# A change to a kernel

A Trainium2 kernel in raw Bass. Each change is traced through the code before it is run; then its result is given, and at the end why.

## The inputs

The reference program's inputs, by name, type and shape:

~~~text
L0_attn_x: float32 [8, 256, 256]
L0_attn_Wq: float32 [256, 2048]
L0_attn_bq: float32 [2048]
L0_attn_Wk: float32 [256, 2048]
L0_attn_bk: float32 [2048]
L0_attn_Wv: float32 [256, 2048]
L0_attn_bv: float32 [2048]
L0_attn_Wo: float32 [2048, 256]
L0_attn_bo: float32 [256]
L0_ffn_router: float32 [256, 8]
L0_ffn_w_up_gate: float32 [8, 256, 352]
L0_ffn_w_down: float32 [8, 176, 256]
L0_ffn_shared_w_up_gate: float32 [256, 1408]
L0_ffn_shared_w_down: float32 [704, 256]
~~~

## The kernel

This version passes the check below. Parts that the changes do not touch are left out, as marked.

~~~python
from contextlib import ExitStack
import concourse.bass as bass
from concourse import mybir
P = 128
F32 = mybir.dt.float32
F32R = mybir.dt.float32r
BF16 = mybir.dt.bfloat16
U32 = mybir.dt.uint32
ALU = mybir.AluOpType
ACT = mybir.ActivationFunctionType
AX_X = mybir.AxisListType.X
LN_EPS = 1e-5
MASKED = -3.0e38
CHUNK = 512
CT = CHUNK // P
CAP_FACTOR = 1.25
TOP_K = 2
D_HEAD = 128
class Split:
    def __init__(self, ctx, nc, name, shape):
        self.hi = ctx.enter_context(nc.sbuf_tensor(name + "_hi", shape, F32R))
        self.lo = ctx.enter_context(nc.sbuf_tensor(name + "_lo", shape, F32R))
def matmul3(nc, out, stationary, moving, first, last, **kw):
    (s_hi, s_lo), (m_hi, m_lo) = stationary, moving
    nc.tensor.matmul(out, s_hi, m_hi, start=first, stop=False, **kw)
    nc.tensor.matmul(out, s_hi, m_lo, start=False, stop=False, **kw)
    return nc.tensor.matmul(out, s_lo, m_hi, start=False, stop=last, **kw)
def pair(split, *at):
    return split.hi[at], split.lo[at]
def sub_rounded(eng, out_lo, full, hi):
    return eng.tensor_tensor(out_lo, full, hi.bitcast(F32), ALU.subtract)
# ... lines 32 to 34 left out
def hold(eng, sem, value):
    eng.wait_ge(sem, value)
    eng.nop(nofuse=True)
class Consts:
    def __init__(self, ctx, nc, n_experts):
        sb = lambda name, shape, dt: ctx.enter_context(nc.sbuf_tensor(name, shape, dt))
        self.ident = sb("ident", [P, P], F32)
        self.ident_bf = sb("ident_bf", [P, P], BF16)
        self.before = sb("before", [P, P], BF16)
# ... lines 44 to 49 left out
    def build(self, pool, sem):
        E = self.expert_id.shape[1]
# ... lines 52 to 83 left out
class LayerNorm:
    def __init__(self, ctx, sems, nc, tag, D):
        sb = lambda name, shape: ctx.enter_context(nc.sbuf_tensor(tag + name, shape, F32))
# ... lines 87 to 91 left out
        sem = lambda name: sems.new(tag + name)
# ... lines 93 to 99 left out
    def vector(self, dve, X, c, u):
# ... lines 101 to 108 left out
        dve.tensor_scalar(self.var_eps[:], self.mean_var[:, :, 1], LN_EPS, None,
                          ALU.add).then_inc(self.s_step, 1)
# ... lines 111 to 120 left out
    def transpose(self, nc, pe, consts, ps, c, u):
        pe.wait_ge(self.s_xn, c + 1)
        for k in range(self.KD):
            for a in range(CT):
                at = (4 + 2 * u + k) * CHUNK + a * P
                ins = nc.tensor.transpose(ps[:, at:at + P], self.xn[u][:, a, k * P:(k + 1) * P], consts.ident[:])
            ins.then_inc(self.s_tp, 1)
    def split_hi(self, nc, act, XT, ps, c, u):
        for k in range(self.KD):
            act.wait_ge(self.s_tp, 1 + 2 * c + k + 1)
            b = (4 + 2 * u + k) * CHUNK
            nc.scalar.activation(XT.hi[:, k, bass.ds(c * CHUNK, CHUNK)], ps[:, b:b + CHUNK], ACT.Copy).then_inc(self.s_hi, 1)
    def split_lo(self, nc, dve, XT, ps, c, u):
        for k in range(self.KD):
            dve.wait_ge(self.s_hi, 2 * c + k + 1)
            b = (4 + 2 * u + k) * CHUNK
            cols = bass.ds(c * CHUNK, CHUNK)
            sub_rounded(nc.vector, XT.lo[:, k, cols], ps[:, b:b + CHUNK], XT.hi[:, k, cols]).then_inc(self.s_lo, 1)
def ffn_block(sems, nc, tag, ps, C, X, w, x_in, out, xbuf, ybuf, fill_xbuf):
    D, E = w["router"].shape
    I = w["w_down"].shape[1]
    J = w["shared_w_down"].shape[0]
# ... lines 143 to 145 left out
    KD = D // P
# ... lines 147 to 153 left out
    HALF = CAP // 2
    NOSLOT = 4 * E * CAP
    UPS = 2 * NJ - 1
    with ExitStack() as ctx:
        sb = lambda name, shape, dt=F32: ctx.enter_context(nc.sbuf_tensor(tag + name, shape, dt))
        sem = lambda name: sems.new(tag + name)
        ln = LayerNorm(ctx, sems, nc, tag, D)
# ... lines 161 to 223 left out
        s_exp, s_cw = sem("gap_exp"), sem("combine_w")
# ... lines 225 to 228 left out
        bank = lambda b, n=CHUNK, p=P: ps[0:p, b * CHUNK:b * CHUNK + n]
# ... lines 230 to 245 left out
        def act_silu(act, n):
            for q in range(NJ):
# ... lines 248 to 250 left out
                nc.scalar.activation(SG[0:m, q % 2, :], bank(2 * (q % 2), p=m), ACT.Silu).then_inc(s_sg, 1)
# ... lines 252 to 271 left out
        def pe_down(pe, n):
            pe.wait_ge(s_hlo, 1 + NJ * (n + 1))
            pe.wait_ge(s_hhi, 1 + NJ * (n + 1))
            for a in range(CT):
                pe.wait_ge(s_y, 1 + CT * n + max(a - 1, 0))
                o = bank(4 + a % 2, D)
                for q in range(NJ):
                    m = jrows(q)
                    cols = slice(q * CHUNK + a * P, q * CHUNK + (a + 1) * P)
# ... lines 281 to 283 left out
        def dve_y(dve, n, c):
            for a in range(CT):
                dve.wait_ge(s_dn, 1 + CT * n + a + 1)
                x = X[:, bass.ds(c * CT + a, 1), :]
                nc.vector.scalar_tensor_tensor(out=x, in0=bank(4 + a % 2, D),
                                               scalar=0.5, in1=x, op0=ALU.mult, op1=ALU.add).then_inc(s_y, 1)
        block = ctx.enter_context(nc.Block())
        @block.sync
        def _(sp):
# ... lines 293 to 299 left out
            for k in range(KD):
                for z in range(2):
                    src = w["shared_w_up_gate"][k * P:(k + 1) * P, z * J:(z + 1) * J]
                    sp.dma_start(raw_up[:, k, 0:2 * P * JF].rearrange("p (j z n) -> p j z n", z=2, n=P)[:, :, z, :],
                                 src[:, 0:P * JF].rearrange("p (j n) -> p j n", n=P)).then_inc(s_wu_raw, 16)
                    sp.dma_start(raw_up[:, k, 2 * P * JF + z * JR:2 * P * JF + (z + 1) * JR],
                                 src[:, P * JF:J]).then_inc(s_wu_raw, 16)
# ... lines 307 to 309 left out
            if fill_xbuf:
# ... lines 311 to 313 left out
                for z in range(2):
                    sp.dma_start(xbuf[z * half * P:(z + 1) * half * P, :].rearrange("(p r) d -> p r d", p=P),
                                 C.zeros[:, None, :].broadcast_to([P, half, D])).then_inc(s_fill, 16)
            def load_up(e):
                src = w["w_up_gate"][bass.ds(e, 1), :, :].rearrange("a (k p) n -> p (a k) n", p=P)
                for dst, at, n in ((0, 0, P), (P, I, P), (2 * P, P, IR), (2 * P + 64, I + P, IR)):
                    sp.dma_start(raw_wu[:, :, dst:dst + n], src[:, :, at:at + n]).then_inc(s_ewu, 16)
            def load_down(e):
                src = w["w_down"][bass.ds(e, 1), :, :].rearrange("a i d -> (a i) d")
                sp.dma_start(raw_wd[:, 0, :], src[0:P, :]).then_inc(s_ewd, 16)
                sp.dma_start(raw_wd[0:IR, 1, :], src[P:I, :]).then_inc(s_ewd, 16)
            def load_rows(e):
                sp.dma_start(XE[:], xbuf[bass.ds(e * CAP, CAP), :].rearrange("(s p) d -> p s d", p=P)).then_inc(s_xe, 16)
            def store_rows(e):
                sp.wait_ge(s_eo, 1 + ST * (e + 1))
                sp.dma_start(ybuf[bass.ds(e * CAP, CAP), :].rearrange("(s p) d -> p s d", p=P), OE[:]).then_inc(s_ybuf, 16)
# ... lines 330 to 359 left out
        def _(pool):
# ... lines 361 to 385 left out
            def expert(e):
                for z in range(4):
# ... lines 388 to 391 left out
                    cols = slice((z // 2) * HALF, (z // 2 + 1) * HALF)
                    nc.gpsimd.tensor_copy(EH[0][z % 2][0:m, cols], HF[0:m, z % 2, 0:HALF]).then_inc(s_ehhi, 1)
# ... lines 394 to 398 left out
            def gather(j, r):
# ... lines 400 to 403 left out
                nc.gpsimd.tensor_copy(GS[:, s, :], GIX[:, bass.ds(c, 1), r % CT::CT]).then_inc(s_gix, 1)
# ... lines 405 to 419 left out
        def _(act):
# ... lines 421 to 429 left out
            with act.Fori(0, NCH // 2) as i:
                for u in range(2):
                    ln.split_hi(nc, act, XT, ps, 2 * i + u, u)
                for u in range(2):
                    act.wait_ge(s_ltp, 2 * i + u + 1)
                    nc.scalar.activation(LT[:, u, :], bank(4 + u, p=64), ACT.Copy).then_inc(s_lt, 1)
                act_silu(act, i)
            act.wait_ge(s_slot, 1 + 5 * NCH)
            nc.scalar.activation(GAP[:], GAP[:], ACT.Exp).then_inc(s_exp, 1)
# ... lines 439 to 446 left out
            def rows(e):
                for g, (s0, ns) in enumerate(TG):
                    act.wait_ge(s_etp, 3 * e + g + 1)
                    src = bank(4 + g, ns * D).rearrange("p (s k t) -> p k s t", k=KD, t=P)
                    dst = XET.hi[:, :, s0 * P:(s0 + ns) * P].rearrange("p k (s t) -> p k s t", t=P)
                    split_hi(dst, src).then_inc(s_ext_hi, 1)
            def silus(e):
                for z in range(4):
# ... lines 455 to 457 left out
                    nc.scalar.activation(SG[0:m, z % 2, 0:HALF], bank((0, 2, 3, 1)[z], HALF, m), ACT.Silu).then_inc(s_esg, 1)
            def outs(e):
                act.wait_ge(s_oe_free, 1 + e)
                for s in range(ST):
                    act.wait_ge(s_edn, 1 + ST * e + s + 1)
                    nc.scalar.activation(OE[:, s, :], bank(7 - 4 * (s % 2), D), ACT.Copy).then_inc(s_eo, 1)
# ... lines 464 to 477 left out
        def _(dve):
# ... lines 479 to 486 left out
            sub_rounded(nc.vector, RT[:, :, 32:32 + E], raw_r[:], RT[:, :, 0:E]).then_inc(s_rt, 1)
            dve.wait_ge(s_su_hi, KD)
            for k in range(KD):
                sub_rounded(nc.vector, SU.lo[:, k, :], raw_up[:, k, :], SU.hi[:, k, :]).then_inc(s_su_lo, 1)
            dve.wait_ge(s_sd_hi, 2)
            sub_rounded(nc.vector, SD.lo[:, 0:JF, :], raw_dn[:, 0:JF, :], SD.hi[:, 0:JF, :]).then_inc(s_sd_lo, 1)
            sub_rounded(nc.vector, SD.lo[0:JR, JF, :], raw_dn[0:JR, JF, :], SD.hi[0:JR, JF, :]).then_inc(s_sd_lo, 1)
            if x_in is not None:
                dve.wait_ge(s_x, 16 * NCH)
            def rank(c, u):
# ... lines 497 to 516 left out
                nc.vector.tensor_tensor(M[u][:], OH[u][:, 0:CT, :], OH[u][:, CT:2 * CT, :], ALU.add).then_inc(s_chosen, 1)
                dve.wait_ge(s_chosen, c + 1)
                nc.vector.tensor_reduce(MS[:], M[u][:].rearrange("p a e -> p e a"), AX_X, ALU.add).then_inc(s_rank, 1)
            def slots(c, u):
# ... lines 521 to 526 left out
                nc.vector.tensor_reduce(PK[:], POS[:], AX_X, ALU.add).then_inc(s_slot, 1)
# ... lines 528 to 530 left out
                nc.vector.scalar_tensor_tensor(out=SLOT[:], in0=PK[:], scalar=float(CAP - 1), in1=BASE[u][:],
                                               op0=ALU.min, op1=ALU.add).then_inc(s_slot, 1)
                dve.wait_ge(s_slot, 1 + 5 * c + 3)
                nc.vector.tensor_copy(GIX[:, bass.ds(c, 1), :], SLOT[:]).then_inc(s_slot, 1)
                nc.vector.tensor_tensor(SCI[u][:], SLOT[:], OVER[:], ALU.add).then_inc(s_slot, 1)
            with dve.Fori(0, NCH // 2) as i:
# ... lines 537 to 542 left out
                for u in range(2):
                    rank(2 * i + u, u)
                    if u == 0:
                        dve.wait_ge(s_rank, 6 * (2 * i) + 6)
                        dve.wait_ge(s_pos, 1 + 2 * i)
                        nc.vector.tensor_tensor(CARRY[1][:], CARRY[0][:], MS[:], ALU.add).then_inc(s_carry, 1)
# ... lines 549 to 555 left out
                nc.vector.tensor_tensor(CARRY[0][:], CARRY[1][:], MS[:], ALU.add).then_inc(s_carry, 1)
# ... lines 557 to 559 left out
            dve.wait_ge(s_exp, 1)
            nc.vector.tensor_scalar(inv, gap, 1.0, None, ALU.add).then_inc(s_cw, 1)
            dve.wait_ge(s_cw, 1)
            nc.vector.reciprocal(inv, inv).then_inc(s_cw, 1)
# ... lines 564 to 571 left out
            def weights_up(e):
                dve.wait_ge(s_ewu_hi, e + 1)
                sub_rounded(nc.vector, WU.lo[:], raw_wu[:], WU.hi[:]).then_inc(s_ewu_lo, 1)
            def weights_down(e):
                dve.wait_ge(s_ewd_hi, e + 1)
                sub_rounded(nc.vector, WD.lo[:], raw_wd[:], WD.hi[:]).then_inc(s_ewd_lo, 1)
            def rows(e):
                for g, (s0, ns) in enumerate(TG):
                    dve.wait_ge(s_ext_hi, 3 * e + g + 1)
                    for k in range(KD):
                        src = bank(4 + g, ns * D).rearrange("p (s k t) -> p k s t", k=KD, t=P)[:, k]
                        cols = slice(s0 * P, (s0 + ns) * P)
                        hi = XET.hi[:, k, cols].rearrange("p (s t) -> p s t", t=P)
                        ins = sub_rounded(nc.vector, XET.lo[:, k, cols].rearrange("p (s t) -> p s t", t=P), src, hi)
                    ins.then_inc(s_ext_lo, 1)
            def prod(e, z):
# ... lines 588 to 593 left out
                nc.vector.tensor_tensor(HF[0:m, z % 2, 0:HALF], SG[0:m, z % 2, 0:HALF],
                                        ps[p0:p0 + m, b * CHUNK:b * CHUNK + HALF], ALU.mult).then_inc(s_eprod, 1)
            def h_lo(e, z):
                m = P if z % 2 == 0 else IR
                cols = slice((z // 2) * HALF, (z // 2 + 1) * HALF)
                dve.wait_ge(s_ehhi, 1 + 4 * e + z + 1)
                sub_rounded(nc.vector, EH[1][z % 2][0:m, cols], HF[0:m, z % 2, 0:HALF],
                            EH[0][z % 2][0:m, cols]).then_inc(s_ehlo, 1)
# ... lines 602 to 616 left out
            def combine(j, r):
                t, s = (NT // 2) * j + r, r % 4
                c = (NCH // 2) * j + r // CT
                x = X[:, bass.ds(t, 1), :]
                dve.wait_ge(s_gat[s], 32 * (2 * j + r // 4 + 1))
                dve.wait_ge(s_y, 1 + CT * (NCH // 2 + j))
                for k in range(TOP_K):
                    dve.wait_ge(s_comb, 1 + 2 * t + k)
                    nc.vector.scalar_tensor_tensor(out=x, in0=G[:, s, k, :], scalar=CW[:, bass.ds(c, 1), k * CT + r % CT],
                                                   in1=x, op0=ALU.mult, op1=ALU.add).then_inc(s_comb, 1)
# ... lines 627 to 639 left out
        def _(pe):
# ... lines 641 to 644 left out
            with pe.Fori(0, NCH // 2) as i:
                pe.wait_ge(s_y, 1 + CT * i)
                ln.transpose(nc, pe, C, ps, 2 * i, 0)
                pe.wait_ge(s_slot, 1 + 5 * 2 * i)
                ln.transpose(nc, pe, C, ps, 2 * i + 1, 1)
                for u in range(2):
                    c = 2 * i + u
                    pe.wait_ge(ln.s_lo, 2 * c + 2)
                    for k in range(KD):
                        for z, m in enumerate((XT.hi, XT.lo)):
                            ins = nc.tensor.matmul(bank(4 + u, p=64), RT[:, k, :], m[:, k, bass.ds(c * CHUNK, CHUNK)],
                                                   start=(k == 0 and z == 0), stop=(k == KD - 1 and z == 1))
                    ins.then_inc(s_ltp, 1)
                for u in range(2):
                    pe.wait_ge(s_lt, 2 * i + u + 1)
                    for a in range(CT):
                        at = 6 * CHUNK + (u * CT + a) * E
                        ins = nc.tensor.matmul(ps[:, at:at + E], LT[:, u, a * P:(a + 1) * P], C.fold[:], start=True, stop=True)
# ... lines 663 to 665 left out
                for u in range(2):
# ... lines 667 to 669 left out
                    for a in range(CT):
                        at = 7 * CHUNK + (u * CT + a) * E
                        o = ps[:, at:at + E]
                        nc.tensor.matmul(o, C.before[:], M[u][:, a, :], start=True, stop=False)
                        for b in range(a):
                            nc.tensor.matmul(o, C.ones[:], M[u][:, b, :], start=False, stop=False)
                        ins = nc.tensor.matmul(o, C.ones[:], CARRY[u][:], start=False, stop=True)
# ... lines 677 to 679 left out
            def transposes(e):
                pe.wait_ge(s_xe, 16 * (e + 1))
                pe.wait_ge(s_ext_lo, 1 + 3 * e)
                for g, (s0, ns) in enumerate(TG):
                    for s in range(ns):
                        for k in range(KD):
                            at = (4 + g) * CHUNK + s * D + k * P
                            ins = nc.tensor.transpose(ps[:, at:at + P], XE[:, s0 + s, k * P:(k + 1) * P], C.ident[:])
                    ins.then_inc(s_etp, 1)
            def up(e):
                pe.wait_ge(s_ewu_lo, e + 1)
                pe.wait_ge(s_ext_lo, 1 + 3 * e + 3)
                for z, (col, m, b) in enumerate([(0, P, 0), (P, P, 1), (2 * P, 64 + IR, 2),
# ... lines 693 to 697 left out
                    for k in range(KD):
                        ins = matmul3(nc, bank(b, HALF, m), pair(WU, slice(None), k, slice(col, col + m)),
                                      pair(XET, slice(None), k, slice(h * HALF, (h + 1) * HALF)), k == 0, k == KD - 1)
                    ins.then_inc(s_eup, 1)
            def down(e):
                pe.wait_ge(s_ewd_lo, e + 1)
                pe.wait_ge(s_ehlo, 1 + 4 * e + 4)
                for s in range(ST):
                    pe.wait_ge(s_eo, 1 + ST * e + max(s - 1, 0))
                    o = bank(7 - 4 * (s % 2), D)
                    for i, m in enumerate((P, IR)):
                        ins = matmul3(nc, o, (EH[0][i][0:m, s * P:(s + 1) * P], EH[1][i][0:m, s * P:(s + 1) * P]),
                                      pair(WD, slice(0, m), i), i == 0, i == 1)
# ... lines 711 to 725 left out
def attention_block(sems, nc, tag, ps, C, X, io):
    T, D = X.shape[1] * P, X.shape[2]
    HD = io["L0_attn_Wq"].shape[1]
    NB, S = io["L0_attn_x"].shape[0:2]
    NH = HD // D_HEAD
    KD = D // P
    HG = 4
    NG = NH // HG
    NPAIR = NB // 2
    NIT = NG * NPAIR
    GW = HG * D_HEAD
    NCH = T // CHUNK
    SCALE = 1.0 / float(D_HEAD) ** 0.5
    assert 2 * S == CHUNK == GW and S == 2 * P and KD == 2 and NCH == NPAIR and D == 2 * P
    with ExitStack() as ctx:
        sb = lambda name, shape, dt=F32: ctx.enter_context(nc.sbuf_tensor(tag + name, shape, dt))
        sem = lambda name: sems.new(tag + name)
        ln = LayerNorm(ctx, sems, nc, tag, D)
        XT = Split(ctx, nc, tag + "xT", [P, KD, T])
        XV = Split(ctx, nc, tag + "xT_pair", [P, KD, CHUNK])
        RK = sb("raw_k", [P, HG, KD, D_HEAD])
# ... lines 747 to 749 left out
        WQ = Split(ctx, nc, tag + "wq", [P, KD, HD])
        WK = Split(ctx, nc, tag + "wk", [P, HG, KD, D_HEAD])
        WV = Split(ctx, nc, tag + "wv", [P, KD, GW])
        WO = Split(ctx, nc, tag + "wo", [P, HG, D])
        BIAS = sb("bias", [P, 3, NH])
        BROW = sb("bias_rows", [3 * NH, P])
        BO = sb("bo", [P, D])
        Q = Split(ctx, nc, tag + "q", [P, 2, HG * S])
# ... lines 758 to 770 stand in the diff
        s_wq_hi, s_wq_lo = sem("wq_hi"), sem("wq_lo")
        s_rv, s_ro = sem("raw_v_in"), sem("raw_o_in")
        s_wk, s_wv, s_wo = sem("wk"), sem("wv"), sem("wo")
        s_bo = sem("bo_added")
        s_xv = sem("xv_in")
        s_sc = sem("scores")
        s_mx, s_nm = sem("max"), sem("neg_max")
        s_exp = sem("exp")
        s_rs = sem("rsum")
# ... lines 780 to 802 stand in the diff
        @block.sync
        def _(sp):
            def load_k(g, j):
                sp.dma_start(RK[:, j, :, :], io["L0_attn_Wk"][:, bass.ds(g * GW + j * D_HEAD, D_HEAD)]
                             .rearrange("(k p) n -> p k n", p=P)).then_inc(s_rk[j], 16)
            def load_v(g):
                sp.dma_start(RV[:], io["L0_attn_Wv"][:, bass.ds(g * GW, GW)]
                             .rearrange("(k p) n -> p k n", p=P)).then_inc(s_rv, 16)
            def load_o(g):
                sp.dma_start(RO[:], io["L0_attn_Wo"][bass.ds(g * GW, GW), :]
                             .rearrange("(h p) n -> p h n", p=P)).then_inc(s_ro, 16)
            def load_pair(p):
                cols = bass.ds(p * CHUNK, CHUNK)
                for to, at in ((XV.hi, XT.hi), (XV.lo, XT.lo)):
                    sp.dma_start(to[:].bitcast(F32), at[:, :, cols].bitcast(F32)).then_inc(s_xv, 16)
            def load_q(r):
                sp.dma_start(RQ[:, r % 2, :, :], io["L0_attn_Wq"][:, r * QC * P:(r + 1) * QC * P]
# ... lines 820 to 826 left out
            for z, name in enumerate(("L0_attn_bq", "L0_attn_bk", "L0_attn_bv")):
                sp.dma_start(BROW[z * NH:(z + 1) * NH, :], io[name].rearrange("(h p) -> h p", p=P)).then_inc(s_bias, 16)
            sp.dma_start(BO[:], io["L0_attn_bo"][None, :].broadcast_to([P, D])).then_inc(s_bias, 16)
            for r in range(2, NQ):
                sp.wait_ge(s_wq_lo, r - 1)
                load_q(r)
            sp.wait_ge(ln.s_lo, 2)
            sp.wait_ge(ln.s_hi, 2)
# ... lines 835 to 841 stand in the diff
                sp.wait_ge(s_wk, 2 * HG * (g + 1))
                for j in range(HG):
                    load_k(g + 1, j)
                sp.wait_ge(s_wv, 2 * (g + 1))
                load_v(g + 1)
                pairs(g, NPAIR)
                sp.wait_ge(s_wo, 2 * HG * (g + 1))
                load_o(g + 1)
            pairs(NG - 1, NPAIR - 1)
            sp.wait_ge(s_xv, 32 * NIT)
        @block.gpsimd
        def _(pool):
            def split(dst_hi, dst_lo, raw, sem, count):
                nc.gpsimd.tensor_copy(dst_hi, raw).then_inc(sem, 1)
                pool.wait_ge(sem, count + 1)
                sub_rounded(nc.gpsimd, dst_lo, raw, dst_hi).then_inc(sem, 1)
            def split_k(g, j):
                hold(pool, s_rk[j], 16 * (g + 1))
                split(WK.hi[:, j], WK.lo[:, j], RK[:, j], s_wk, 2 * (HG * g + j))
            def split_v(g):
                hold(pool, s_rv, 16 * (g + 1))
                split(WV.hi[:], WV.lo[:], RV[:], s_wv, 2 * g)
# ... lines 864 to 874 stand in the diff
                    ln.pool(nc.gpsimd, C, 2 * i + u)
                if i == 0:
                    for j in range(HG):
                        split_k(0, j)
                    split_v(0)
                for u in range(2):
                    c = 2 * i + u
                    pool.wait_ge(s_bias, 64)
                    pool.wait_ge(ln.s_xn, c + 1)
                    x = X[:, c * CT:(c + 1) * CT, :]
                    nc.gpsimd.tensor_tensor(x, x, BO[:, None, :].broadcast_to([P, CT, D]), ALU.add).then_inc(s_bo, 1)
            split_o(0, 0)
# ... lines 887 to 902 stand in the diff
                            split_v(g + 1)
                        if j == HG - 1:
                            pool.wait_ge(s_eh, HG + n - 2)
                            split_o(g + 1, 0)
            with pool.Fori(0, NG - 1) as g:
# ... lines 908 to 910 left out
        def _(act):
            for i in range(NCH // 2):
                for r in range(i * NQ // 2, (i + 1) * NQ // 2):
                    act.wait_ge(s_wq_in[r % 2], 16 * (r // 2 + 1))
                    cols = slice(r * QC * P, (r + 1) * QC * P)
                    nc.scalar.activation(WQ.hi[:, :, cols], RQ[:, r % 2, :, :], ACT.Copy).then_inc(s_wq_hi, 1)
                for u in range(2):
                    ln.split_hi(nc, act, XT, ps, 2 * i + u, u)
            act.wait_ge(s_bcol, 1)
            def weightsT(n):
# ... lines 921 to 973 stand in the diff
                for u in range(2):
                    if i:
                        dve.wait_ge(ln.s_tp, 1 + 4 * i)
                    ln.vector(nc.vector, X, 2 * i + u, u)
                for u in range(2):
                    ln.split_lo(nc, dve, XT, ps, 2 * i + u, u)
                for r in range(i * NQ // 2, (i + 1) * NQ // 2):
                    cols = slice(r * QC * P, (r + 1) * QC * P)
                    dve.wait_ge(s_wq_hi, r + 1)
# ... lines 983 to 989 stand in the diff
                    dve.wait_ge(s_pt_hi, 2 * n + b + 1)
                    sub_rounded(nc.vector, PT.lo[:, b, :], bank(TB[b], 3 * P), PT.hi[:, b, :]).then_inc(s_pt_lo, 1)
            def maxes(n):
                dve.wait_ge(s_sc, n + 1)
                nc.vector.tensor_reduce(MX[:], ps[:, 0:2 * CHUNK].rearrange("p (b n) -> p b n", b=2)[:, :, 0:3 * P]
                                        .rearrange("p b (t s) -> p b t s", s=P), AX_X, ALU.max).then_inc(s_mx, 1)
                dve.wait_ge(s_mx, 2 * n + 1)
# ... lines 997 to 1084 stand in the diff
                    for t in range(2):
                        at = SB[b] * CHUNK + t * P
                        o, width = ps[:, at:at + (t + 1) * P], (t + 1) * P
                        matmul3(nc, o, q(t), k(t), True, False)
                        ins = nc.tensor.matmul(o[:, width - P:width], C.ident_bf[:], C.causal[:], start=False, stop=True)
                ins.then_inc(s_sc, 1)
            def keys(m, b, j, p):
# ... lines 1092 to 1102 stand in the diff
                    if r >= 2:
                        pe.wait_ge(s_qf, NQ * it + r - 1)
# ... lines 1105 to 1111 stand in the diff
                            ins = matmul3(nc, o, pair(WQ, slice(None), k, slice(col, col + P)), moving,
# ... lines 1113 to 1156 stand in the diff
                        else:
# ... lines 1158 to 1191 stand in the diff
    w = {k: io["L0_ffn_" + k] for k in ("router", "w_up_gate", "w_down", "shared_w_up_gate", "shared_w_down")}
    E = w["router"].shape[1]
    CAP = -(-int(T * TOP_K * CAP_FACTOR) // E)
    o = out.rearrange("b t d -> (b t) d")
    xbuf = nc.dram_tensor("expert_in", (E * CAP, D), F32, kind="Internal").ap()
    ybuf = nc.dram_tensor("expert_out", (E * CAP, D), F32, kind="Internal").ap()
    with ExitStack() as ctx:
        ps = ctx.enter_context(nc.psum_tensor("ps", [P, 8 * CHUNK], F32))
        X = ctx.enter_context(nc.sbuf_tensor("x", [P, T // P, D], F32))
        C = Consts(ctx, nc, E)
        first_sems = Sems(nc)
        ffn_block(first_sems, nc, "f1_", ps, C, X, w, x, None, xbuf, ybuf, True)
        first_sems.clear()
        attention_block(Sems(nc), nc, "at_", ps, C, X, io)
        ffn_block(Sems(nc), nc, "f2_", ps, C, X, w, None, o, xbuf, ybuf, False)
# ... lines 1207 to 1209 left out
def kernel(**inputs):
# ... lines 1211 to 1216 left out
    for name in _INS:
        a = _np.ascontiguousarray(inputs[name])
        arrays["in_" + name] = a
        io[name] = nc.dram_tensor("in_" + name, a.shape, _mybir.dt.from_np(a.dtype), kind="ExternalInput").ap()
# ... lines 1221 to 1224 left out
~~~

## The check

Each version is built for the chip and then run in the instruction-level simulator with its race detector on. The run must end, and the outputs must be finite and agree with the reference within bounds. A version can fail by a data race, a semaphore race, a deadlock, NaN or inf, wrong values, a read of memory that it has not written, or a refusal by the build. The simulator fills memory that was never written with NaN and refuses most reads of bytes that still belong to an earlier tile.

## Change 1, to the kernel above

~~~diff
--- before.py
+++ after.py
@@ -758,13 +758,13 @@
         QF = sb("q_full", [P, 2, CHUNK])
         K = Split(ctx, nc, tag + "k", [P, CHUNK])
         V = Split(ctx, nc, tag + "v", [P, CT, GW])
-        PR = sb("weights", [P, 2, 3 * P])
+        PR = sb("weights", [P, 2, 2, 3 * P])
         PT = Split(ctx, nc, tag + "weightsT", [P, 2, 3 * P])
-        O = Split(ctx, nc, tag + "headT", [P, 2, CHUNK])
+        O = Split(ctx, nc, tag + "headT", [P, CHUNK])
         MX = sb("max", [P, 2, 3])
         NM = sb("neg_max", [P, 2, 2])
         SUM = sb("sum", [P, 2, 2])
-        RS = sb("rsum", [P, 2, 2])
+        RS = sb("rsum", [P, 2, 2, 2])
         s_bias, s_bt, s_bcol = sem("bias_in"), sem("biasT_psum"), sem("bias_cols")
         s_rk = [sem(f"raw_k_in{j}") for j in range(HG)]
         s_wq_in = [sem(f"wq_in{u}") for u in range(2)]
@@ -780,23 +780,27 @@
         s_norm = sem("norm")
         s_pt = sem("weightsT_psum")
         s_pt_hi, s_pt_lo = sem("weightsT_hi"), sem("weightsT_lo")
-        s_o, s_o_hi, s_o_lo = sem("head_psum"), sem("head_hi"), sem("head_lo")
         s_pr, s_pr_hi, s_pr_lo = sem("proj_psum"), sem("proj_hi"), sem("proj_lo")
         s_qf = sem("q_full")
         s_eh = sem("out_steps")
         s_ya = sem("y_added")
         bank = lambda b, n=CHUNK: ps[:, b * CHUNK:b * CHUNK + n]
-        SB, OB, YB, PB = (0, 1), 3, 4, 6
-        TB = (2, 0)
+        SB, TB, YB, PB = (0, 1), (2, 3), 4, 6
         QB = HD // D_HEAD
         QT = S // QB
         NQ = QB * 2 * HG * QT // CHUNK
         QC = QB // NQ
-        NPR = HG + CT + NQ
-        M0 = 1 + NQ
-        assert NPR % 2 == 0
-        def tile_of(it, j):
-            return M0 + NPR * it + (CT + j if j else 0)
+        NPR = 2 * HG + CT + NQ
+        assert NPR % 2 == 0 and HG == CT == NQ == 4
+        def key_tile(it, j, first=False):
+            return NQ + NPR * it + (0, 2 + CT, 4 + CT, 6 + CT)[j] + (first and j == 0)
+        def query_tile(it):
+            return 1 if isinstance(it, int) and it == 0 else NPR * it - 1
+        def head_tile(it, j, last=False):
+            return NQ + NPR * it + (1, 3 + CT, 5 + CT, 7 + CT + NQ)[j] - ((1 + NQ) * (last and j == HG - 1))
+        def value_tile(it):
+            return NQ + NPR * it + 2
+        bank_of = lambda m: PB + m % 2
         q_full = lambda r: QF[:, r % 2, :].rearrange("p (c b i) -> p c b i", c=QC, b=2)
         q_cols = lambda q, r: q[:].rearrange("p b (i c) -> p c b i", c=QB)[:, r * QC:(r + 1) * QC]
         block = ctx.enter_context(nc.Block())
@@ -835,7 +839,7 @@
             load_pair(0)
             def pairs(g, n):
                 with sp.Fori(0, n) as p:
-                    sp.wait_ge(s_pr, M0 + NPR * (NPAIR * g + p) + 1 + CT)
+                    sp.wait_ge(s_pr, value_tile(NPAIR * g + p) + CT)
                     sp.wait_ge(ln.s_lo, 2 * NCH)
                     load_pair((p + 1) % NPAIR)
             with sp.Fori(0, NG - 1) as g:
@@ -864,11 +868,11 @@
             def split_o(g, j):
                 hold(pool, s_ro, 16 * (g + 1))
                 split(WO.hi[:, j], WO.lo[:, j], RO[:, j], s_wo, 2 * (HG * g + j))
-            def norms(n):
+            def norms(n, u):
                 for b in range(2):
                     hold(pool, s_rs, 2 * n + b + 1)
                     for t, cols in enumerate((slice(0, P), slice(P, 3 * P))):
-                        nc.gpsimd.tensor_scalar(PR[:, b, cols], PR[:, b, cols], RS[:, b, t:t + 1], None,
+                        nc.gpsimd.tensor_scalar(PR[:, u, b, cols], PR[:, u, b, cols], RS[:, u, b, t:t + 1], None,
                                                 ALU.mult).then_inc(s_norm, 1)
             for i in range(NCH // 2):
                 for u in range(2):
@@ -887,16 +891,16 @@
             def group(g, last):
                 n0 = HG * NPAIR * g
                 for j in range(HG):
-                    norms(n0 + j)
+                    norms(n0 + j, j % 2)
                     if j:
                         pool.wait_ge(s_eh, HG + n0 + j - HG + 1)
                         split_o(g, j)
                 with pool.Fori(1, NPAIR - 1) as p:
                     for j in range(HG):
-                        norms(n0 + HG * p + j)
+                        norms(n0 + HG * p + j, j % 2)
                 for j in range(HG):
                     n = n0 + HG * (NPAIR - 1) + j
-                    norms(n)
+                    norms(n, j % 2)
                     if not last:
                         split_k(g + 1, j)
                         if j == 1:
@@ -921,53 +925,55 @@
                 for b in range(2):
                     act.wait_ge(s_pt, 2 * n + b + 1)
                     nc.scalar.activation(PT.hi[:, b, :], bank(TB[b], 3 * P), ACT.Copy).then_inc(s_pt_hi, 1)
-            def exps(n):
+            def exps(n, u):
+                if not (isinstance(n, int) and n < 2):
+                    act.wait_ge(s_pt, 2 * n - 2)
                 hold(act, s_nm, n + 1)
                 for b in range(2):
                     for t, cols in enumerate((slice(0, P), slice(P, 3 * P))):
                         src = bank(SB[b], 3 * P)[:, cols]
-                        nc.scalar.activation(PR[:, b, cols], src, ACT.Exp, bias=NM[:, b, t:t + 1], scale=SCALE,
+                        nc.scalar.activation(PR[:, u, b, cols], src, ACT.Exp, bias=NM[:, b, t:t + 1], scale=SCALE,
                                              accum_out=SUM[:, b, t:t + 1]).then_inc(s_exp, 1)
             def keys(m, b, h):
                 hold(act, s_pr, m + 1)
-                nc.scalar.activation(K.hi[:], bank(PB + b), ACT.Identity,
-                                     bias=BIAS[:, 1, bass.ds(h, 1)]).then_inc(s_pr_hi, 1)
+                nc.scalar.activation(K.hi[:], bank(b), ACT.Identity, bias=BIAS[:, 1, bass.ds(h, 1)]).then_inc(s_pr_hi, 1)
             def queries(it):
                 for r in range(NQ):
                     act.wait_ge(s_qf, NQ * it + r + 1)
                     nc.scalar.activation(q_cols(Q.hi, r), q_full(r), ACT.Copy).then_inc(s_pr_hi, 1)
-            def heads(n, h, u):
-                if not (isinstance(n, int) and n < 2):
-                    act.wait_ge(s_eh, HG + n - 1)
-                hold(act, s_o, n + 1)
-                nc.scalar.activation(O.hi[:, u, :], bank(OB), ACT.Identity, bias=BIAS[:, 2, bass.ds(h, 1)]).then_inc(s_o_hi, 1)
-            def values(m, b):
+            def head(m, b, h):
+                hold(act, s_pr, m + 1)
+                nc.scalar.activation(O.hi[:], bank(b), ACT.Identity, bias=BIAS[:, 2, bass.ds(h, 1)]).then_inc(s_pr_hi, 1)
+            def values(it):
                 for a in range(CT):
-                    act.wait_ge(s_pr, m + a + 1)
-                    nc.scalar.activation(V.hi[:, a, :], bank(PB + (b + a) % 2), ACT.Copy).then_inc(s_pr_hi, 1)
+                    act.wait_ge(s_pr, value_tile(it) + a + 1)
+                    nc.scalar.activation(V.hi[:, a, :], bank(bank_of(value_tile(0) + a)), ACT.Copy).then_inc(s_pr_hi, 1)
             def steps(it, first, last):
+                g = it // NPAIR
                 for j in range(HG):
-                    n, m, b = HG * it + j, tile_of(it, j), tile_of(0, j) % 2
-                    g = it // NPAIR
+                    n = HG * it + j
                     if not (first and j == 0):
                         weightsT(n - 1)
-                    exps(n)
+                    exps(n, j % 2)
                     if not (last and j == HG - 1):
-                        keys(m, b, g * HG + j + 1 if j < HG - 1 else ((it + 1) // NPAIR) * HG)
-                    if not last and j == HG - 1:
-                        queries(it + 1)
+                        keys(key_tile(it, j, first), bank_of(key_tile(0, j, first)),
+                             g * HG + j + 1 if j < HG - 1 else ((it + 1) // NPAIR) * HG)
+                        if j == HG - 1:
+                            queries(it + 1)
                     if not (first and j == 0):
-                        heads(n - 1, g * HG + j - 1 if j else ((it - 1) // NPAIR) * HG + HG - 1, (j - 1) % 2)
+                        head(head_tile(it, j, last), bank_of(head_tile(0, j, last)),
+                             g * HG + j - 1 if j else ((it - 1) // NPAIR) * HG + HG - 1)
                     if j == 0:
-                        values(m + 1, b + 1)
-            keys(0, 0, 0)
+                        values(it)
+            keys(0, bank_of(0), 0)
             queries(0)
             steps(0, True, False)
             with act.Fori(1, NIT - 1) as it:
                 steps(it, False, False)
             steps(NIT - 1, False, True)
             weightsT(HG * NIT - 1)
-            heads(HG * NIT - 1, NH - 1, (HG - 1) % 2)
+            m = head_tile(NIT - 1, HG - 1, True) + 1
+            head(m, bank_of(m), NH - 1)
         @block.vector
         def _(dve):
             for i in range(NCH // 2):
@@ -983,7 +989,7 @@
                     sub_rounded(nc.vector, WQ.lo[:, :, cols], RQ[:, r % 2, :, :],
                                 WQ.hi[:, :, cols]).then_inc(s_wq_lo, 1)
             dve.wait_ge(s_bt, 1)
-            nc.vector.tensor_copy(BIAS[:].rearrange("p z h -> p (z h)"), bank(OB, 3 * NH)).then_inc(s_bcol, 1)
+            nc.vector.tensor_copy(BIAS[:].rearrange("p z h -> p (z h)"), bank(TB[0], 3 * NH)).then_inc(s_bcol, 1)
             dve.wait_ge(s_bcol, 1)
             def weightsT(n):
                 for b in range(2):
@@ -997,88 +1003,88 @@
                 nc.vector.tensor_tensor(MX[:, :, 1], MX[:, :, 1], MX[:, :, 2], ALU.max).then_inc(s_mx, 1)
                 dve.wait_ge(s_mx, 2 * n + 2)
                 nc.vector.tensor_scalar(NM[:], MX[:, :, 0:2], -SCALE, None, ALU.mult).then_inc(s_nm, 1)
-            def sums(n):
+            def sums(n, u):
                 for b in range(2):
                     dve.wait_ge(s_exp, 4 * n + 2 * b + 2)
-                    nc.vector.reciprocal(RS[:, b, :], SUM[:, b, :]).then_inc(s_rs, 1)
-            def biased_lo(lo, src, bias, hi, sem):
-                nc.vector.scalar_tensor_tensor(out=lo, in0=src, scalar=bias, in1=hi.bitcast(F32),
-                                               op0=ALU.add, op1=ALU.subtract).then_inc(sem, 1)
-            def keys(m, b, h):
+                    nc.vector.reciprocal(RS[:, u, b, :], SUM[:, b, :]).then_inc(s_rs, 1)
+            def biased_lo(m, lo, b, bias, hi):
                 dve.wait_ge(s_pr_hi, m + 1)
-                biased_lo(K.lo[:], bank(PB + b), BIAS[:, 1, bass.ds(h, 1)], K.hi[:], s_pr_lo)
-            def query_bias(m, b, r):
+                nc.vector.scalar_tensor_tensor(out=lo, in0=bank(b), scalar=bias, in1=hi.bitcast(F32),
+                                               op0=ALU.add, op1=ALU.subtract).then_inc(s_pr_lo, 1)
+            def query_bias(it, r):
+                m = query_tile(it) + r
                 dve.wait_ge(s_pr, m + 1)
-                if not (isinstance(m, int) and m == 1):
+                if not (isinstance(it, int) and it == 0 and r == 0):
                     dve.wait_ge(s_pr_lo, m - 1)
                 nc.vector.tensor_tensor(QF[:, r % 2, :].rearrange("p (c t) -> p c t", c=QC),
-                                        bank(PB + b).rearrange("p (c t) -> p c t", c=QC),
+                                        bank(bank_of(query_tile(0) + r)).rearrange("p (c t) -> p c t", c=QC),
                                         BIAS[:, 0, r * QC:(r + 1) * QC, None].broadcast_to([P, QC, CHUNK // QC]),
                                         ALU.add).then_inc(s_qf, 1)
-            def query_lo(m, r):
-                dve.wait_ge(s_pr_hi, m + 1)
-                sub_rounded(nc.vector, q_cols(Q.lo, r), q_full(r), q_cols(Q.hi, r)).then_inc(s_pr_lo, 1)
             def queries(it):
-                m, b = 1 + NPR * it, 1
-                query_bias(m, b, 0)
+                query_bias(it, 0)
                 for r in range(NQ):
                     if r < NQ - 1:
-                        query_bias(m + r + 1, (b + r + 1) % 2, r + 1)
-                    query_lo(m + r, r)
-            def heads(n, h, u):
-                dve.wait_ge(s_o_hi, n + 1)
-                biased_lo(O.lo[:, u, :], bank(OB), BIAS[:, 2, bass.ds(h, 1)], O.hi[:, u, :], s_o_lo)
-            def values(m, b):
+                        query_bias(it, r + 1)
+                    dve.wait_ge(s_pr_hi, query_tile(it) + r + 1)
+                    sub_rounded(nc.vector, q_cols(Q.lo, r), q_full(r), q_cols(Q.hi, r)).then_inc(s_pr_lo, 1)
+            def head(m, b, h):
+                biased_lo(m, O.lo[:], b, BIAS[:, 2, bass.ds(h, 1)], O.hi[:])
+            def values(it):
                 for a in range(CT):
-                    dve.wait_ge(s_pr_hi, m + a + 1)
-                    sub_rounded(nc.vector, V.lo[:, a, :], bank(PB + (b + a) % 2), V.hi[:, a, :]).then_inc(s_pr_lo, 1)
+                    dve.wait_ge(s_pr_hi, value_tile(it) + a + 1)
+                    sub_rounded(nc.vector, V.lo[:, a, :], bank(bank_of(value_tile(0) + a)), V.hi[:, a, :]).then_inc(s_pr_lo, 1)
             def add_y(it):
                 if isinstance(it, int) and it == 0:
                     dve.wait_ge(s_bo, NCH)
                 dve.wait_ge(s_eh, HG + HG * (it + 1))
                 x = X[:, bass.ds((it % NPAIR) * CT, CT), :].rearrange("p c d -> p (c d)")
                 nc.vector.tensor_tensor(x, x, ps[:, YB * CHUNK:(YB + 2) * CHUNK], ALU.add).then_inc(s_ya, 1)
+            def keys(m, b, h):
+                biased_lo(m, K.lo[:], b, BIAS[:, 1, bass.ds(h, 1)], K.hi[:])
             def steps(it, first, last):
+                g = it // NPAIR
                 for j in range(HG):
-                    n, m, b = HG * it + j, tile_of(it, j), tile_of(0, j) % 2
-                    g = it // NPAIR
+                    n = HG * it + j
+                    maxes(n)
                     if not (first and j == 0):
                         weightsT(n - 1)
-                    maxes(n)
-                    sums(n)
+                    sums(n, j % 2)
                     if not (last and j == HG - 1):
-                        keys(m, b, g * HG + j + 1 if j < HG - 1 else ((it + 1) // NPAIR) * HG)
-                    if not last and j == HG - 1:
-                        queries(it + 1)
-                    if not (first and j == 0):
-                        heads(n - 1, g * HG + j - 1 if j else ((it - 1) // NPAIR) * HG + HG - 1, (j - 1) % 2)
-                    if j == 0:
-                        values(m + 1, b + 1)
+                        keys(key_tile(it, j, first), bank_of(key_tile(0, j, first)),
+                             g * HG + j + 1 if j < HG - 1 else ((it + 1) // NPAIR) * HG)
+                        if j == HG - 1:
+                            queries(it + 1)
                     if j == 1 and not first:
                         add_y(it - 1)
-            keys(0, 0, 0)
+                    if not (first and j == 0):
+                        head(head_tile(it, j, last), bank_of(head_tile(0, j, last)),
+                             g * HG + j - 1 if j else ((it - 1) // NPAIR) * HG + HG - 1)
+                    if j == 0:
+                        values(it)
+            keys(0, bank_of(0), 0)
             queries(0)
             steps(0, True, False)
             with dve.Fori(1, NIT - 1) as it:
                 steps(it, False, False)
             steps(NIT - 1, False, True)
             weightsT(HG * NIT - 1)
-            heads(HG * NIT - 1, NH - 1, (HG - 1) % 2)
+            m = head_tile(NIT - 1, HG - 1, True) + 1
+            head(m, bank_of(m), NH - 1)
             add_y(NIT - 1)
         @block.tensor
         def _(pe):
             open_at_one(pe, ln.s_tp, *[s_eh] * HG)
             pe.wait_ge(s_bias, 64)
-            nc.tensor.transpose(bank(OB, 3 * NH), BROW[:], C.ident[0:3 * NH, 0:3 * NH]).then_inc(s_bt, 1)
+            nc.tensor.transpose(bank(TB[0], 3 * NH), BROW[:], C.ident[0:3 * NH, 0:3 * NH]).then_inc(s_bt, 1)
             for i in range(NCH // 2):
                 for u in range(2):
                     if i:
                         pe.wait_ge(ln.s_lo, 2 * (2 * i + u) - 2)
                     ln.transpose(nc, pe, C, ps, 2 * i + u, u)
-            def scores(n, j, m):
-                pe.wait_ge(s_pr_lo, m + 1)
+            def scores(n, j, count):
+                pe.wait_ge(s_pr_lo, count)
                 if not (isinstance(n, int) and n == 0):
-                    pe.wait_ge(s_pt_lo, 2 * n)
+                    pe.wait_ge(s_exp, 4 * n)
                 for b in range(2):
                     q = lambda t: pair(Q, slice(None), b, slice(j * S + t * P, j * S + (t + 1) * P))
                     k = lambda t: pair(K, slice(None), slice(b * S, b * S + (t + 1) * P))
@@ -1092,11 +1098,11 @@
                 if not (isinstance(m, int) and m == 0):
                     pe.wait_ge(s_pr_lo, m - 1)
                 for k in range(KD):
-                    ins = matmul3(nc, bank(PB + b), pair(WK, slice(None), j, k),
+                    ins = matmul3(nc, bank(b), pair(WK, slice(None), j, k),
                                   pair(XT, slice(None), k, bass.ds(p * CHUNK, CHUNK)), k == 0, k == KD - 1)
                 ins.then_inc(s_pr, 1)
             def queries(it):
-                m = 1 + NPR * it
+                m = query_tile(it)
                 p, g = it % NPAIR, it // NPAIR
                 xt = [a[:].rearrange("p k (q b g i) -> p k q b g i", q=NPAIR, b=2, g=NG) for a in (XT.hi, XT.lo)]
                 for r in range(NQ):
@@ -1105,7 +1111,7 @@
                     elif not (isinstance(it, int) and r == 0):
                         pe.wait_ge(s_pr_lo, m + r - 1)
                     for c in range(QC):
-                        o = bank(PB + (1 + r) % 2)[:, c * P:(c + 1) * P]
+                        o = bank(bank_of(query_tile(0) + r))[:, c * P:(c + 1) * P]
                         col = (r * QC + c) * P
                         for k in range(KD):
                             moving = tuple(a[:, k, bass.ds(p, 1), :, bass.ds(g, 1), :] for a in xt)
@@ -1113,44 +1119,49 @@
                                           k == 0, k == KD - 1)
                     ins.then_inc(s_pr, 1)
             pe.wait_ge(s_bcol, 1)
-            def heads(n, j):
+            def head(n, j, m, b):
                 pe.wait_ge(s_pt_lo, 2 * n + 2)
-                if not (isinstance(n, int) and n == 0):
-                    pe.wait_ge(s_o_lo, n)
-                for b in range(2):
-                    v = lambda s: pair(V, slice(None), 2 * b + s, slice(j * D_HEAD, (j + 1) * D_HEAD))
-                    o = bank(OB)[:, b * S:(b + 1) * S]
-                    matmul3(nc, o, v(0), pair(PT, slice(None), b, slice(0, S)), True, False)
-                    ins = matmul3(nc, o[:, P:S], v(1), pair(PT, slice(None), b, slice(S, 3 * P)), False, True)
-                ins.then_inc(s_o, 1)
-            def values(it, m, b):
+                pe.wait_ge(s_pr_lo, m - 1)
+                for z in range(2):
+                    v = lambda t: pair(V, slice(None), 2 * z + t, slice(j * D_HEAD, (j + 1) * D_HEAD))
+                    o = bank(b)[:, z * S:(z + 1) * S]
+                    matmul3(nc, o, v(0), pair(PT, slice(None), z, slice(0, S)), True, False)
+                    ins = matmul3(nc, o[:, P:S], v(1), pair(PT, slice(None), z, slice(S, 3 * P)), False, True)
+                ins.then_inc(s_pr, 1)
+            def values(it):
                 pe.wait_ge(s_xv, 32 * (it + 1))
                 for a in range(CT):
-                    pe.wait_ge(s_pr_lo, m + a - 1)
+                    m = value_tile(it) + a
+                    pe.wait_ge(s_pr_lo, m - 1)
                     for k in range(KD):
-                        ins = matmul3(nc, bank(PB + (b + a) % 2), pair(XV, slice(None), k, slice(a * P, (a + 1) * P)),
+                        ins = matmul3(nc, bank(bank_of(value_tile(0) + a)), pair(XV, slice(None), k, slice(a * P, (a + 1) * P)),
                                       pair(WV, slice(None), k), k == 0, k == KD - 1)
                     ins.then_inc(s_pr, 1)
-            def transposes(n):
+            def transposes(n, u):
+                if not (isinstance(n, int) and n == 0):
+                    pe.wait_ge(s_pt_lo, 2 * n)
                 for b in range(2):
                     pe.wait_ge(s_norm, 4 * n + 2 * b + 2)
                     for i in range(3):
                         at = TB[b] * CHUNK + i * P
-                        ins = nc.tensor.transpose(ps[:, at:at + P], PR[:, b, i * P:(i + 1) * P], C.ident[:])
+                        ins = nc.tensor.transpose(ps[:, at:at + P], PR[:, u, b, i * P:(i + 1) * P], C.ident[:])
                     ins.then_inc(s_pt, 1)
-            def outputs(n, j):
-                pe.wait_ge(s_o_lo, n + 1)
+            def outputs(n, j, m):
+                pe.wait_ge(s_pr_lo, m + 1)
                 for a in range(CT):
                     o = ps[:, YB * CHUNK + a * D:YB * CHUNK + (a + 1) * D]
-                    ins = matmul3(nc, o, pair(O, slice(None), j % 2, slice(a * P, (a + 1) * P)), pair(WO, slice(None), j),
+                    ins = matmul3(nc, o, pair(O, slice(None), slice(a * P, (a + 1) * P)), pair(WO, slice(None), j),
                                   j == 0 and a % 2 == 0, j == HG - 1 and a % 2 == 1, skip_group_check=True)
                 ins.then_inc(s_eh, 1)
             def steps(it, first, last):
                 g = it // NPAIR
                 for j in range(HG):
-                    n, m, b = HG * it + j, tile_of(it, j), tile_of(0, j) % 2
-                    scores(n, j, tile_of(it, j - 1) if j else tile_of(it, 0) - 1)
+                    n = HG * it + j
+                    scores(n, j, key_tile(it, j - 1, first) + 1 if j else query_tile(it) + NQ)
+                    if not (first and j == 0):
+                        transposes(n - 1, (j - 1) % 2)
                     if not (last and j == HG - 1):
+                        m, b = key_tile(it, j, first), bank_of(key_tile(0, j, first))
                         if j < HG - 1:
                             pe.wait_ge(s_wk, 2 * (HG * g + j + 2))
                             keys(m, b, j + 1, it % NPAIR)
@@ -1158,34 +1169,35 @@
                             pe.wait_ge(s_wk, 2 * (HG * ((it + 1) // NPAIR) + 1))
                             keys(m, b, 0, (it + 1) % NPAIR)
                             queries(it + 1)
-                    if j == 1:
-                        pe.wait_ge(s_pr_lo, tile_of(it, 0) + 1 + CT)
-                    if not (first and j == 0):
-                        heads(n - 1, (j - 1) % HG)
-                    if j == 0:
-                        pe.wait_ge(s_wv, 2 * (g + 1))
-                        values(it, m + 1, b + 1)
-                    transposes(n)
                     if j >= 2:
                         if j == 2 and not first:
                             pe.wait_ge(s_ya, it)
                         pe.wait_ge(s_wo, 2 * (HG * g + j - 1))
-                        outputs(n - 2, j - 2)
+                        outputs(n - 2, j - 2, head_tile(it, j - 1))
                     elif not first:
                         pe.wait_ge(s_wo, 2 * (HG * ((it - 1) // NPAIR) + j + 3))
-                        outputs(n - 2, j + 2)
+                        outputs(n - 2, j + 2, head_tile(it, 0) if j else head_tile(it - 1, HG - 1))
+                    if j == 1:
+                        pe.wait_ge(s_pr_lo, value_tile(it) + CT)
+                    if not (first and j == 0):
+                        head(n - 1, (j - 1) % HG, head_tile(it, j, last), bank_of(head_tile(0, j, last)))
+                    if j == 0:
+                        pe.wait_ge(s_wv, 2 * (g + 1))
+                        values(it)
             pe.wait_ge(s_wk, 2)
             pe.wait_ge(ln.s_lo, 2 * NCH)
-            keys(0, 0, 0, 0)
+            keys(0, bank_of(0), 0, 0)
             pe.wait_ge(s_wq_lo, NQ)
             queries(0)
             steps(0, True, False)
             with pe.Fori(1, NIT - 1) as it:
                 steps(it, False, False)
             steps(NIT - 1, False, True)
-            outputs(HG * NIT - 2, HG - 2)
-            heads(HG * NIT - 1, HG - 1)
-            outputs(HG * NIT - 1, HG - 1)
+            m = head_tile(NIT - 1, HG - 1, True)
+            transposes(HG * NIT - 1, (HG - 1) % 2)
+            outputs(HG * NIT - 2, HG - 2, m)
+            head(HG * NIT - 1, HG - 1, m + 1, bank_of(m + 1))
+            outputs(HG * NIT - 1, HG - 1, m + 1)
 def macaron(nc, io, out):
     x = io["L0_attn_x"].rearrange("b t d -> (b t) d")
     T, D = x.shape
~~~

### Trace

1. Hunks in order.
 - Tiles: `PR` and `RS` gain a two-slot dimension, and `O` loses one.
 - Semaphores and banks: `s_o*` go. Banks become `SB` 0,1; `TB` 2,3; `YB` 4,5; `PB` 6,7. `NPR` becomes 16, and `tile_of` gives way to `key_tile`, `query_tile`, `head_tile`, `value_tile`.
 - SP: `pairs` waits on `value_tile + CT`.
 - Pool: `norms` takes slot u.
 - ACT: `exps` gains a wait on `s_pt`; heads move onto `s_pr`/`s_pr_hi`.
 - DVE: `maxes` moves before `weightsT`, and heads use `s_pr_lo`.
 - PE: the bias transpose moves to bank 2, `scores` waits on `s_exp`, and `transposes(n-1)` runs one step later.

2. Build items. S=256 and QB·QT=256, so NQ=256·8/512=4 and the assert holds. `PR` grows 3072 bytes per partition and `RS` by 16, while `O` hi and lo shrink 2048 each, so space falls. `O.hi[:]` is [P,512], matching `bank(b)`. `RS[:, u, b, t:t+1]` is still [P,1]. The head's `scalar_tensor_tensor` has one PSUM input. `key_tile` adds a bool to a register expression; a Python bool is an int, and nothing printed refuses it.

3. Does the PE issue order match the numbers?
 - Prologue: key 0, queries 1..4.
 - it=0: j=0 key 4+0+1=5, values 6..9; j=1 key 10, head 11; j=2 key 12, head 13; j=3 key 14, queries `query_tile(1)`=15..18, head 4+15=19.
 - it=1: key 20, head 21, values 22..25, key 26, head 27, 28, 29, key 30, queries 31..34, head 35.
 - Last trip: no key or queries at j=3, so the head is 19−5=14 relative to 16·it, and the final head is m+1=15.
 
 Every number is used once and in sequence. ACT and DVE go key, queries, head, values within a step, the same order. 16·it is even, so parities taken at it=0 hold.

4. Can a bank of 6/7 be overwritten early? Keys, heads and values wait `s_pr_lo >= m-1`, so tile m-2 has had its lo pass, which itself waited for ACT's hi. Head 19 waits 18, covering query 17 in bank 7. Key 5 waits 4, covering query 3. Queries r>=2 wait `s_qf` for r-2's bias read, the only PSUM reader; r=1 waits for the key's lo; r=0 of trip 1 waits 14, covering head 13. The prologue key waits `ln.s_lo` at 2*NCH, so the LayerNorm banks are drained.

5. Scores banks 0/1. Readers of n-1 are `maxes` and `exps`. `pe.wait_ge(s_exp, 4 * n)` needs all four activations of each earlier n, and those waited `s_nm`, which follows the maxima. Inputs: count at it=0, j=0 is 1+4=5, which is tiles 0..4; at it=1 it is 15+4=19, tiles 0..18; at j=1 it is the key's number plus one. K and Q rewrites follow key and query matmuls queued after `scores(n)`; the tensor-engine page has matmuls start and end in program order.

6. `PR` and `RS`, the riskiest new double buffer. Could `exps(n)` overwrite what `transposes(n-2)` still reads? `act.wait_ge(s_pt, 2 * n - 2)` counts two increments per n, so 0..n-2 are finished; n=2 waits 2, n=5 waits 8. The skipped n=0,1 have no earlier user. `RS[u]` is rewritten by `sums(n)` after `s_exp` 4n+2, hence after that wait, hence after `s_norm` 4(n-2)+4: `norms(n-2)` is done. HG=4 keeps j%2 equal to n%2.

7. `SUM` and `NM` keep one copy. ACT runs `weightsT(n-1)` before `exps(n)`; its `s_pt` goes back through `s_norm` to `s_rs`, so both reciprocals of n-1 have ended. `NM` is rewritten after `s_sc`, which followed `s_exp` 4n. Moving `maxes` earlier breaks neither.

8. `PT` and banks 2/3. `transposes(n)` waits `s_pt_lo` 2n, so both banks have been read. For n=0 the earlier user of bank 2 is the bias copy, ended by PE's `s_bcol` wait. ACT rewrites `PT.hi` after `s_pt` of n; `head(n-1)` sits ahead of `transposes(n)` on PE, in the epilogue too.

9. `O` has one slot. PE issues `outputs(n-2)` before `head(n-1)`, and ACT writes `O.hi` only after that head's `s_pr`, so the reads are over. Indices: at j=2 `head_tile(it,1)` is head n-2; at j=1 `head_tile(it,0)`; at j=0 `head_tile(it-1,3)`=19 for it=1, head 2, and W_o row j+2=2. Epilogue: m, then m+1. These agree. In the head's matmuls, z=1's start clears bits of the bank after z=0 has finished accumulating, and the PSUM page says data stays.

10. V, XV, weights. V is rewritten after `head` of the last j, ahead on PE; `head` at j=1 waits `value_tile + CT`, all four lo tiles. SP's `value_tile + CT` means the four value matmuls ended before XV is reloaded. `split_v(g+1)` follows `norms` at j=1, whose scores are behind the values. `split_k(g+1, j)` follows `norms(n)`, behind the key matmul that used `WK[j]`.

11. Is there a cycle?
 - Step n: scores(n) needs exps(n-1) and key lo, both of step n-1.
 - transposes(n-1) needs norms(n-1), from sums(n-1) in step n-1.
 - DVE's maxes come first, then ACT `weightsT(n-1)`, exps(n), DVE sums(n), keys.
 - PE's outputs(n-2) need a lo from step n-1; `add_y(it-1)` at j=1 needs outputs(4it-1), issued before that step's head, while DVE does its head after `add_y`.
 - PE's `s_ya` wait at j=2 follows.
 - Pool's `s_eh` wait HG+n-2 needs outputs(n-3), of step n-1; `split_o(g+1,0)` is first wanted two steps into the next trip.
 
 Nothing loops back.

12. Bank users elsewhere: `YB` 4,5 is first written at it=0, j=2, long after the LayerNorm reads. `s_pr`, `s_pr_hi` and `s_pr_lo` each have one incrementing engine. The `s_bo` wait is skipped for a register `it`, but `outputs` wait on `s_wo`, raised by Pool behind the bias adds. The left-out lines show no use of removed names that could be judged.

13. Weighing: no fault was found. The riskiest access is `exps(n)` writing the `PR` slot, closed by `act.wait_ge(s_pt, 2 * n - 2)`. The expectation is that the version passes; what doubt remains lies in register expressions and unseen lines.

Verdict before the run: it passes the check (chance of passing: 88 in 100).

### Result

The version failed with a data race.

~~~text
PsumBankConflict: PSUM bank conflict (core 0): PE WRITE(ps) and the earlier Activation READ(ps) both use PSUM bank 7, partitions 0-31, and nothing orders them: the earlier instruction is Activation instruction #195 and engine PE is only synchronized with Activation instructions through #194.
Prior Instruction I-3407 : ACT Activation out=[dt.float32r@at_headT_hi_set:[[512, 128], [1, 512]]] in=[dt.float32@ps_set+3584:[[4096, 128], [1, 512]], dt.float32@at_bias_set+33:[[48, 128], [1, 1]], 1, 0] func=ActivationFunctionType.Identity  update:S[at_proj_hi]++1
Current Instruction I-4697 :  PE Matmult out=[dt.float32@ps_set+3584:[[4096, 128], [1, 128]]] in=[dt.float32r@at_xT_hi_set+512:[[4096, 128], [256, 2], [1, 64]], dt.float32r@at_wq_hi_set:[[4096, 128], [1, 128]]] start_tensor_calc=True stop_tensor_calc=False tile_size=(128, 128) tile_position=(0, 0) 
~~~

## Trying a fix

PE writes bank 7 (`ps_set+3584` is 7·512) from `at_wq_hi_set` and `at_xT_hi_set+512`: this is `queries(1)`, r=0, tile 15. The unordered Activation #195 reads bank 7 into `at_headT_hi` with bias 33, which is 32 plus head 1: tile 13, at j=2 of trip 0. PE knows Activation only through #194, the hi pass of key 12, through the `scores` count of 13. The condition `isinstance(it, int) and r == 0` was meant for the prologue, but the peeled trip passes the int 1, so the wait for 14 is skipped. Formerly tile m-2 was a key already covered by `scores`; moving heads onto banks 6/7 and `s_pr` put a head there. The skip must apply to `it` 0 alone. The other printed first-use tests already exclude only uses without an earlier user.

~~~diff
--- before.py
+++ after.py
@@ -1109,5 +1109,5 @@
                     if r >= 2:
                         pe.wait_ge(s_qf, NQ * it + r - 1)
-                    elif not (isinstance(it, int) and r == 0):
+                    elif not (isinstance(it, int) and it == 0 and r == 0):
                         pe.wait_ge(s_pr_lo, m + r - 1)
                     for c in range(QC):
~~~

With `it` 1 and r=0 the wait is `s_pr_lo` 14, so the lo pass of tile 13 has ended, and with it the Activation read it waited for. Deadlock looks unlikely: that pass belongs to DVE's step j=2 and needs PE work issued before these queries; the loop trips already wait in the same form. Recounting the other bank, `PR`, `PT` and `O` reuses found no second race. What remains is a fault hidden in later trips or left-out lines. Chance of passing: 90 in 100.

The patched version passed the check.

The run confirms that the `it == 0` term removes the reported race; the patched version was not run on a chip. The patch cures the fault and keeps the whole change. Only `queries(1)` gains a wait, so tile 15 can no longer overlap head 13's passes. One claim is too wide: "exclude only uses without an earlier user". `transposes(0)` follows the bias copy in bank 2, and the prologue key follows LayerNorm; `s_bcol` and `ln.s_lo` cover them.

## Why change 1 failed

The rule comes from the message and the PSUM page: two engines that use one PSUM bank and quadrant must be ordered, even where one or both of them only read. A guard that skips a wait is sound only if the bank has no earlier user on another engine, or if something else already orders the access after that user. Before the change that reader was a key, and the `scores` wait at j=3 covered it, which hid the loose guard. A chip is exposed to `PSUM_COLLISION` or a lost head tile (not run).

The trace in hindsight. Step 4 went wrong: "r=0 of trip 1 waits 14, covering head 13". It took the wait for granted without evaluating its condition. The context line `elif not (isinstance(it, int) and r == 0):` is printed in the diff, and `steps(0, True, False)` with `queries(it + 1)` shows that trip 1's queries are called with an integer. Evaluating `not (True and True)` gives no wait. From `queries(2)` on `it` is a register value and the wait is emitted.

Step 3's numbering held, and it supplied the fact that needed the wait: the tile two before query 15 is now a head. Step 13 inherited the error and ranked `PR` as the riskiest access.

To carry over. When a change renumbers shared PSUM tiles, evaluate every "first time" guard for each peeled call, including one that passes `it + 1` as a Python integer. Then name the wait that covers the tile two back in the same bank.
